# A change to a kernel

A Trainium2 kernel in Tile for eight cores. Each change is traced through the code before it is run; then its result is given, and at the end why.

## The inputs

From the reference program:

~~~python
kernel_name = 'mk_adj_resnorm_d2_adj_r2_60d248'
~~~

The reference program's inputs, by name, type and shape, before any split over the cores:

~~~text
x: bfloat16 [32, 256, 128]
adj: bfloat16 [32, 256, 256]
L0_gnn_w_se: bfloat16 [3, 128]
L0_gnn_b_se: bfloat16 [3]
L0_gnn_conv1_w: bfloat16 [128, 128, 1]
L0_gnn_bn1_g: bfloat16 [128]
L0_gnn_bn1_b: bfloat16 [128]
L0_gnn_bn1_m: bfloat16 [128]
L0_gnn_bn1_v: bfloat16 [128]
L0_gnn_conv2_w: bfloat16 [128, 128, 17]
L0_gnn_bn2_g: bfloat16 [128]
L0_gnn_bn2_b: bfloat16 [128]
L0_gnn_bn2_m: bfloat16 [128]
L0_gnn_bn2_v: bfloat16 [128]
L0_gnn_w_msg: bfloat16 [128, 128]
L0_gnn_b_msg: bfloat16 [128]
L0_gnn_w_ih: bfloat16 [384, 256]
L0_gnn_b_ih: bfloat16 [384]
L0_gnn_w_hh: bfloat16 [384, 128]
L0_gnn_b_hh: bfloat16 [384]
L1_gnn_eps: bfloat16 [1]
L1_gnn_W1: bfloat16 [128, 256]
L1_gnn_b1: bfloat16 [256]
L1_gnn_W2: bfloat16 [256, 128]
L1_gnn_b2: bfloat16 [128]
~~~

## The kernel

This version passes the check below.

~~~python
import concourse.bass as bass
from concourse import mybir
from concourse.libnrt import (
    PhysicalAddress,
    get_dma_mask_from_physical,
    logical_to_physical_core_id,
)
ACT = mybir.ActivationFunctionType
ALU = mybir.AluOpType
BF = mybir.dt.bfloat16
F32 = mybir.dt.float32
EPS = 1e-5
CHIP = [list(range(8))]
ET = mybir.EngineType
def input_shard_spec():
    R = ("core_a", "core_b", "hbm")
    return {"x": (R, None, None), "adj": (R, None, None)}
PRC = [10, 20, 20.4, 20.45]
PRH = [10.5, 20.5, 30.5, 40.5]
PRA = [7, 15]
class Plan:
    HOP = {"pe": 195.0, "act": 160.0, "dve": 155.0, "pool": 90.0}
    T0 = {"pe": 10000.0, "act": 11000.0, "dve": 11800.0, "pool": 11900.0}
    SAME = {"pe": 0.0, "act": 110.0, "dve": 125.0, "pool": 60.0}
    NBANK = 8
    def __init__(self):
        self.ops = []
        self.writer = {}
        self.avail = {}
    def load(self, key, t):
        self.avail[key] = t
    def op(self, eng, dur, fn, r=(), w=(), prio=0.0, alloc=(), free=()):
        i = len(self.ops)
        deps = set()
        ready = 0.0
        for k in r:
            if k in self.writer:
                deps.update(self.writer[k])
            elif k in self.avail:
                ready = max(ready, self.avail[k])
            else:
                raise KeyError(k)
        for k in w:
            self.writer.setdefault(k, []).append(i)
        self.ops.append(dict(eng=eng, dur=dur, fn=fn, deps=sorted(deps), ready=ready, prio=prio, alloc=tuple(alloc), free=tuple(free)))
        return i
    def run(self):
        ops = self.ops
        end = [None] * len(ops)
        start = [None] * len(ops)
        clock = dict(self.T0)
        todo = set(range(len(ops)))
        banks = {}
        freed = [0.0] * self.NBANK
        while todo:
            best = None
            for i in todo:
                o = ops[i]
                if any(end[d] is None for d in o["deps"]):
                    continue
                e = o["eng"]
                t = max(clock[e], o["ready"])
                for d in o["deps"]:
                    t = max(t, end[d] + (self.SAME[e] if ops[d]["eng"] == e else self.HOP[ops[d]["eng"]]))
                n = len(o["alloc"])
                if n:
                    fr = sorted(f for f in freed if f is not None)
                    if len(fr) < n:
                        continue
                    t = max(t, fr[n - 1])
                if best is None or (t, o["prio"], i) < best[0]:
                    best = ((t, o["prio"], i), e)
            assert best is not None, "no op can run"
            tmin, e = best[0][0], best[1]
            cand = []
            for i in todo:
                o = ops[i]
                if o["eng"] != e or any(end[d] is None for d in o["deps"]):
                    continue
                t = max(clock[e], o["ready"])
                for d in o["deps"]:
                    t = max(t, end[d] + (self.SAME[e] if ops[d]["eng"] == e else self.HOP[ops[d]["eng"]]))
                n = len(o["alloc"])
                if n:
                    fr = sorted(f for f in freed if f is not None)
                    if len(fr) < n:
                        continue
                    t = max(t, fr[n - 1])
                if t <= tmin + 60.0:
                    cand.append((o["prio"], i, t))
            _, i, t = min(cand)
            o = ops[i]
            start[i], end[i] = t, t + o["dur"]
            clock[e] = end[i]
            for k in o["alloc"]:
                j = min((f, j) for j, f in enumerate(freed) if f is not None)[1]
                banks[k] = j
                freed[j] = None
            for k in o["free"]:
                freed[banks.pop(k)] = end[i] + self.HOP[o["eng"]]
            todo.remove(i)
        return sorted(range(len(ops)), key=lambda i: (start[i], i)), start, end
def kernel(tc, ins, outs):
    nc = tc.nc
    out = outs[0]
    I = lambda n: ins[n][tuple(slice(None) for _ in ins[n].shape)]
    L0 = lambda n: I("L0_gnn_" + n)
    L1 = lambda n: I("L1_gnn_" + n)
    with (
        tc.sbuf_pool(name="const", bufs=1) as cp,
        tc.psum_pool(name="ps", bufs=8) as pp,
    ):
        g, v, act, pe, sp = nc.gpsimd, nc.vector, nc.scalar, nc.tensor, nc.sync
        T = {}
        def sb(name, shape, dt=BF):
            T[name] = cp.tile(shape, dt, name=name)
            return T[name]
        def psum(name, shape, dt=F32):
            T[name] = pp.tile(shape, dt, tag="ps", name=name)
            return T[name]
        w2n = sb("w2n", [128, 128 * 17])
        bn2 = sb("bn2", [128, 4])
        bn1 = sb("bn1", [128, 4])
        vb = sb("vb", [128, 8])
        wseT = sb("wseT", [128, 3])
        bseb = sb("bseb", [128, 3])
        c1n = sb("c1n", [128, 128])
        wmn = sb("wmn", [128, 128])
        W1 = sb("W1", [128, 256])
        W2 = sb("W2", [128, 2, 128])
        b2b = sb("b2b", [128, 128])
        epsb = sb("epsb", [128, 1])
        bmz = sb("bmz", [128, 128])
        e0 = sb("e0", [128, 128])
        ident = sb("ident", [128, 128])
        half = sb("half", [128, 128])
        cen = sb("cen", [128, 128])
        ncen = sb("ncen", [128, 128])
        fs = sb("fs", [128, 2], F32)
        gtok = sb("gtok", [128, 8, 128])
        hpad = sb("hpad", [128, 4, 272])
        every = sb("every", [128, 4, 8, 256])
        dummy = sb("dummy", [128, 1], F32)
        t2 = sb("t2", [128, 4], F32)
        t1 = sb("t1", [128, 4], F32)
        dg = sb("dg", [128, 128])
        xT1 = sb("xT", [128, 1, 1024])
        xTf = xT1[:, 0, :]
        xT = xTf.rearrange("p (b n) -> p b n", b=4)
        perm = sb("perm", [128, 2, 2, 128])
        G = sb("G", [128, 8, 128])
        F = sb("F", [128, 8, 128])
        nsq = sb("nsq", [128, 8], F32)
        s2 = sb("s2", [128, 8, 3], F32)
        cwT = sb("cwT", [128, 2, 128])
        w2T = sb("w2T", [128, 17, 128])
        wiT = sb("wiT", [128, 2, 384])
        whT1 = sb("whT", [128, 1, 384])
        whT = whT1[:, 0, :]
        adjT1 = sb("adjT", [128, 2, 1024])
        adjT = adjT1[:].rearrange("p u (b n) -> p u b n", b=4)
        vf = sb("vf", [128, 8], F32)
        hb = sb("hb", [128, 2], F32)
        ep1 = sb("ep1", [128, 1], F32)
        epsI = sb("epsI", [128, 128])
        W2c = sb("W2c", [128, 2, 128])
        b2c = sb("b2c", [128, 128])
        wmean = sb("wmean", [128, 3], F32)
        A = sb("A", [128, 4, 2, 256])
        ee = sb("ee", [128, 4, 2, 256])
        msg = sb("msg", [128, 4, 2, 128])
        xn = sb("xn", [128, 4, 256])
        xc = sb("xc", [128, 4, 256])
        x1 = sb("x1", [128, 4, 2, 128])
        x1b = sb("x1b", [128, 4, 2, 128])
        hT = sb("hT", [128, 4, 256])
        h1 = sb("h1", [128, 4, 2, 256])
        o = sb("o", [128, 4, 256])
        hn, tr, rh, tz, nn, q_, u_, w_ = (sb(n, [128, 4, 256]) for n in ("hn", "tr", "rh", "tz", "nn", "q_", "u_", "w_"))
        sq = sb("sq", [128, 8, 128], F32)
        st = sb("st", [128, 8, 2, 6], F32)
        mv = sb("mv", [128, 8, 2, 2], F32)
        rs = sb("rs", [128, 8, 2], F32)
        ve = sb("ve", [128, 8, 2], F32)
        nexp = sb("nexp", [128, 2], F32)
        ceps = sb("ceps", [128, 2], F32)
        def col(n):
            return n.rearrange("(p f) -> p f", f=1)
        order = tc.manual_schedule(engines={ET.PE, ET.Activation, ET.DVE, ET.Pool, ET.SP})
        order.__enter__()
        av = I("adj").rearrange("b n m -> (b n) m")
        act.dma_start(out=wseT[:], in_=L0("w_se").rearrange("k d -> d k"))
        sp.dma_start_transpose(out=xT1[:], in_=I("x").rearrange("b n d -> (b n) d"))
        g.dma_start(out=bseb[:], in_=L0("b_se").rearrange("(o k) -> o k", o=1).to_broadcast([128, 3]))
        act.dma_start(out=c1n[:], in_=L0("conv1_w").rearrange("o i k -> o (i k)"))
        g.dma_start(out=bn2[:, 0:1], in_=col(L0("bn2_v")))
        act.dma_start(out=wmn[:], in_=L0("w_msg"))
        v.memset(dummy[:], 0.0)
        act.activation(dummy[:], dummy[:], ACT.Exp)
        g.dma_start(out=bn2[:, 1:2], in_=col(L0("bn2_g")))
        sp.dma_start_transpose(out=adjT1[:, :, 0:512], in_=av[0:512, :])
        g.dma_start(out=bn1[:, 0:1], in_=col(L0("bn1_v")))
        act.dma_start(out=bn1[:, 1:2], in_=col(L0("bn1_g")))
        sp.dma_start(out=w2n[:], in_=L0("conv2_w").rearrange("o i k -> o (i k)"))
        act.dma_start(out=bn1[:, 2:3], in_=col(L0("bn1_m")))
        sp.dma_start_transpose(out=adjT1[:, :, 512:1024], in_=av[512:1024, :])
        act.dma_start(out=bn1[:, 3:4], in_=col(L0("bn1_b")))
        sp.dma_start_transpose(out=wiT[:], in_=L0("w_ih"))
        sp.dma_start_transpose(out=whT1[:], in_=L0("w_hh"))
        sp.dma_start(out=vb[:, 0:3], in_=L0("b_ih").rearrange("(g p) -> p g", p=128))
        sp.dma_start(out=vb[:, 3:6], in_=L0("b_hh").rearrange("(g p) -> p g", p=128))
        for j, n in ((2, "bn2_m"), (3, "bn2_b")):
            sp.dma_start(out=bn2[:, j : j + 1], in_=col(L0(n)))
        sp.dma_start(out=epsb[:], in_=L1("eps").rearrange("(o d) -> o d", o=1).to_broadcast([128, 1]))
        sp.dma_start(out=W1[:], in_=L1("W1"))
        sp.dma_start(out=W2[:], in_=L1("W2").rearrange("(j p) d -> p j d", p=128))
        sp.dma_start(out=vb[:, 6:8], in_=L1("b1").rearrange("(g p) -> p g", p=128))
        sp.dma_start(out=b2b[:], in_=L1("b2").rearrange("(o d) -> o d", o=1).to_broadcast([128, 128]))
        g.memset(ident[:], 0.0)
        g.affine_select(out=ident[:], in_=ident[:], compare_op=ALU.not_equal, fill=1.0, base=0, pattern=[[-1, 128]], channel_multiplier=1)
        v.memset(nexp[:], -0.5)
        v.memset(ceps[:, 0:1], (4 * EPS / 128) ** 0.5)
        v.memset(ceps[:, 1:2], (EPS / 128) ** 0.5)
        v.memset(bmz[:].bitcast(F32), 0.0)
        v.memset(gtok[:].rearrange("p a b -> p (a b)").bitcast(F32), 0.0)
        v.memset(hpad[:, :, 0:8], 0.0)
        v.memset(hpad[:, :, 264:272], 0.0)
        v.tensor_copy(e0[:], ident[:, 0:1].to_broadcast([128, 128]))
        v.tensor_reduce(out=fs[:, 0:1], in_=ident[:, 0:3], op=ALU.add, axis=mybir.AxisListType.X)
        v.tensor_reduce(out=fs[:, 1:2], in_=ident[:, 3:9], op=ALU.add, axis=mybir.AxisListType.X, negate=True)
        v.tensor_scalar(fs[:, 0:1], fs[:, 0:1], 2.0, None, op0=ALU.mult)
        ev = every[:].rearrange("p a b c -> p (a b c)").bitcast(F32)
        g.dma_start(out=bmz[0:1, :], in_=L0("b_msg").rearrange("(o d) -> o d", o=1))
        P = Plan()
        for k, t in dict(xT0=11750, xT1=11750, wse=11950, bse=12000, c1=12200, wm=12400, bn1=13400, adjT0=13300, adjT1=13300, adjT2=15900, adjT3=15900, bmz=13500,
                         bn2s=12800, w2=15000, wiT=16600, whT=16900, vb=17500, bn2r=17700, eps=18000, W1=18300, W2=18700, b2b=19500,
                         ident=11400, consts=12000).items():
            P.load(k, t)
        op = P.op
        def mm(out_, lhsT, rhs, s, e):
            pe.matmul(out_, lhsT=lhsT, rhs=rhs, start=s, stop=e)
        PEC = 0.515
        CP, CH = PRC, PRH
        def f_bn2():
            g.tensor_scalar(t2[:, 0:1], bn2[:, 0:1], EPS, None, op0=ALU.add)
            g.tensor_tensor(out=t2[:, 0:1], in0=t2[:, 0:1], in1=nexp[:, 0:1], op=ALU.pow)
        op("pool", 650, f_bn2, r=["bn2s"], w=["t2a"], prio=2)
        op("dve", 70, lambda: v.tensor_tensor(t2[:, 1:2], t2[:, 0:1], bn2[:, 1:2], op=ALU.mult), r=["t2a"], w=["t2b"], prio=2)
        op("dve", 163, lambda: v.tensor_scalar(dg[:], ident[:], t2[:, 1:2], None, op0=ALU.mult), r=["t2b", "ident"], w=["dg"], prio=2)
        op("dve", 70, lambda: v.tensor_tensor(t2[:, 2:3], t2[:, 1:2], bn2[:, 2:3], op=ALU.mult), r=["t2b", "bn2r"], w=["t2c"], prio=9)
        op("dve", 70, lambda: v.tensor_tensor(t2[:, 3:4], bn2[:, 3:4], t2[:, 2:3], op=ALU.subtract), r=["t2c"], w=["bias2"], prio=9)
        bias2 = t2[:, 3:4]
        op("pool", 650, lambda: (g.tensor_scalar(t1[:, 0:1], bn1[:, 0:1], EPS, None, op0=ALU.add), g.tensor_tensor(out=t1[:, 0:1], in0=t1[:, 0:1], in1=nexp[:, 0:1], op=ALU.pow)), r=["bn1"], w=["t1a"], prio=2)
        op("dve", 70, lambda: v.tensor_tensor(t1[:, 1:2], t1[:, 0:1], bn1[:, 1:2], op=ALU.mult), r=["t1a"], w=["t1b"], prio=2)
        op("dve", 70, lambda: v.tensor_tensor(t1[:, 2:3], t1[:, 1:2], bn1[:, 2:3], op=ALU.mult), r=["t1b"], w=["t1c"], prio=2)
        op("dve", 70, lambda: v.tensor_tensor(t1[:, 3:4], bn1[:, 3:4], t1[:, 2:3], op=ALU.subtract), r=["t1c"], w=["sc1"], prio=2)
        op("pool", 492, lambda: g.tensor_scalar(cen[:], ident[:], -1.0 / 128, None, op0=ALU.add), r=["consts"], w=["cen"], prio=50)
        op("pool", 492, lambda: g.tensor_scalar(ncen[:], cen[:], -1.0, None, op0=ALU.mult), r=["cen"], w=["ncen"], prio=50)
        op("pool", 492, lambda: g.tensor_scalar(half[:], ident[:], 0.5, None, op0=ALU.mult), r=["consts"], w=["half"], prio=50)
        def f():
            g.memset(perm[:], 0.0)
            g.affine_select(out=perm[:], in_=perm[:], compare_op=ALU.not_equal, fill=1.0, base=0, pattern=[[128, 2], [-1, 2], [-2, 128]], channel_multiplier=1)
        op("pool", 1000, f, r=["consts"], w=["perm"], prio=55)
        for c in range(4):
            op("pool", 881, lambda c=c: g.memset(ev[:, 1024 * c : 1024 * c + 1024], 0.0), r=["consts"], w=["every"], prio=60 + c)
        ccm = [None, None]
        def f():
            ccm[0] = tc.collective(replica_groups=CHIP, shared_outs=[every[:]], sems=4)
            ccm[1] = ccm[0].__enter__()
        op("pool", 1500, f, r=["every"], w=["cc"], prio=65)
        Gf = G[:].rearrange("p a b -> p (a b)")
        Ff = F[:].rearrange("p a b -> p (a b)")
        for h in range(2):
            sl = slice(4 * h, 4 * h + 4)
            def f(h=h):
                pse = psum(f"pse{h}", [128, 4, 3])
                for i in range(4):
                    c = (4 * h + i) * 128
                    mm(pse[:, i, :], xTf[:, c : c + 128], wseT[:], True, True)
            op("pe", 110, f, r=[f"xT{h}", "wse"], w=[f"pse{h}"], prio=1, alloc=[f"pse{h}"])
            op("dve", 95, lambda h=h, sl=sl: v.tensor_tensor(gtok[:, sl, 0:3], T[f"pse{h}"][:], bseb[:].unsqueeze(1).to_broadcast([128, 4, 3]), op=ALU.add),
               r=[f"pse{h}", "bse"], w=[f"gs{h}"], prio=1, free=[f"pse{h}"])
            op("dve", 80, lambda sl=sl: v.tensor_tensor(s2[:, sl], gtok[:, sl, 0:3], gtok[:, sl, 0:3], op=ALU.mult), r=[f"gs{h}"], w=[f"s2{h}"], prio=1)
            op("dve", 80, lambda sl=sl: v.tensor_tensor(gtok[:, sl, 3:6], gtok[:, sl, 0:3], gtok[:, sl, 0:3], op=ALU.mult), r=[f"gs{h}"], w=[f"hi{h}"], prio=1)
            op("dve", 80, lambda sl=sl: v.tensor_tensor(gtok[:, sl, 6:9], s2[:, sl], gtok[:, sl, 3:6], op=ALU.subtract), r=[f"s2{h}", f"hi{h}"], w=[f"lo{h}"], prio=1)
            op("dve", 90, lambda sl=sl: v.tensor_reduce(out=nsq[:, sl], in_=s2[:, sl], op=ALU.add, axis=mybir.AxisListType.X, negate=True), r=[f"s2{h}"], w=[f"nsq{h}"], prio=1.5)
            def f(h=h):
                pgt = psum(f"pgt{h}", [128, 512], BF)
                for i in range(4):
                    pe.transpose(pgt[:, i * 128 : i * 128 + 128], gtok[:, 4 * h + i, :], ident[:])
            op("pe", 430, f, r=[f"gs{h}", f"hi{h}", f"lo{h}"], w=[f"pgt{h}"], prio=1, alloc=[f"pgt{h}"])
            op("dve", 330, lambda h=h: v.tensor_copy(Gf[:, 512 * h : 512 * h + 512], T[f"pgt{h}"][:]), r=[f"pgt{h}"], w=[f"G{h}", f"_G{h}"], prio=1)
            op("act", 478, lambda h=h: act.activation(Ff[:, 512 * h : 512 * h + 512], T[f"pgt{h}"][:], ACT.Identity, bias=fs[:, 1:2], scale=fs[:, 0:1]),
               r=[f"pgt{h}", f"_G{h}", "consts"], w=[f"F{h}"], prio=1, free=[f"pgt{h}"])
        def f():
            pc = psum("pc", [128, 256], BF)
            pe.transpose(pc[:, 0:128], c1n[:], ident[:])
            pe.transpose(pc[:, 128:256], wmn[:], ident[:])
        op("pe", 215, f, r=["c1", "wm"], w=["pc"], prio=1.8, alloc=["pc"])
        op("dve", 200, lambda: v.tensor_copy(cwT[:].rearrange("p a b -> p (a b)"), T["pc"][:]), r=["pc"], w=["cwT"], prio=1.8, free=["pc"])
        w2v = w2n[:].rearrange("o (i k) -> o i k", k=17)
        for j in range(5):
            ks = list(range(4 * j, min(17, 4 * j + 4)))
            def f(j=j, ks=ks):
                p = psum(f"pw{j}", [128, len(ks), 128])
                for i, k in enumerate(ks):
                    mm(p[:, i, :], w2v[:, :, k], dg[:], True, True)
            op("pe", 108 * len(ks), f, r=["w2", "dg"], w=[f"pw{j}"], prio=4, alloc=[f"pw{j}"])
            ng = 128 * len(ks)
            dst = w2T[:, ks[0] : ks[-1] + 1, :].rearrange("p a b -> p (a b)")
            if j % 2 == 0:
                op("act", 60 + ng, lambda j=j, dst=dst: act.copy(dst, T[f"pw{j}"][:].rearrange("p a b -> p (a b)")), r=[f"pw{j}"], w=[f"w2T{j}"], prio=4, free=[f"pw{j}"])
            else:
                op("dve", 66 + 1.04 * ng, lambda j=j, dst=dst: v.tensor_copy(dst, T[f"pw{j}"][:].rearrange("p a b -> p (a b)")), r=[f"pw{j}"], w=[f"w2T{j}"], prio=4, free=[f"pw{j}"])
        op("dve", 163, lambda: (v.tensor_scalar(ep1[:], epsb[:], 1.0, None, op0=ALU.add), v.tensor_scalar(epsI[:], ident[:], ep1[:], None, op0=ALU.mult)), r=["eps"], w=["epsI"], prio=9)
        op("dve", 300, lambda: (v.tensor_copy(vf[:], vb[:]), v.tensor_tensor(hb[:], vf[:, 0:2], vf[:, 3:5], op=ALU.add), v.tensor_scalar(hb[:], hb[:], 0.5, None, op0=ALU.mult)), r=["vb"], w=["vf"], prio=9)
        def f():
            v.tensor_reduce(out=wmean[:, 0:2], in_=W2[:], op=ALU.add, axis=mybir.AxisListType.X)
            v.tensor_reduce(out=wmean[:, 2:3], in_=b2b[:], op=ALU.add, axis=mybir.AxisListType.X)
        op("dve", 500, f, r=["W2", "b2b"], w=["wmn"], prio=30)
        op("dve", 70, lambda: v.tensor_scalar(wmean[:], wmean[:], 1.0 / 128, None, op0=ALU.mult), r=["wmn"], w=["wmn2"], prio=30)
        def f():
            for j in range(2):
                v.tensor_scalar(W2c[:, j, :], W2[:, j, :], wmean[:, j : j + 1], None, op0=ALU.subtract)
            v.tensor_scalar(b2c[:], b2b[:], wmean[:, 2:3], None, op0=ALU.subtract)
        op("dve", 490, f, r=["wmn2"], w=["W2c"], prio=30)
        AP_ = PRA
        for h in range(2):
            bs = slice(2 * h, 2 * h + 2)
            pr = AP_[h]
            def f(h=h, bs=bs):
                p = psum(f"p1{h}", [128, 2, 256])
                mm(p[:], cwT[:, 0, :], xT[:, bs, :], True, True)
            op("pe", 512 * PEC, f, r=["cwT", f"xT{h}"], w=[f"p1{h}"], prio=pr, alloc=[f"p1{h}"])
            op("act", 670, lambda h=h, bs=bs: act.activation(
                hpad[:, bs, 8:264], T[f"p1{h}"][:],
                ACT.Relu, bias=t1[:, 3:4], scale=t1[:, 1:2]), r=[f"p1{h}", "sc1"], w=[f"hp{h}"], prio=pr, free=[f"p1{h}"])
            def f(h=h):
                p = psum(f"pm{h}", [128, 4, 128])
                mm(p[:], e0[:], bmz[:].unsqueeze(1).to_broadcast([128, 4, 128]), True, False)
                for i in range(4):
                    mm(p[:, i, :], xT[:, 2 * h + i // 2, (i % 2) * 128 : (i % 2) * 128 + 128], cwT[:, 1, :], False, i == 3)
            op("pe", 1024 * PEC, f, r=["cwT", f"xT{h}", "bmz", "consts"], w=[f"pm{h}"], prio=pr, alloc=[f"pm{h}"])
            op("dve", 598, lambda h=h, bs=bs: v.tensor_scalar(msg[:, bs].rearrange("p a b c -> p (a b c)"), T[f"pm{h}"][:].rearrange("p a b -> p (a b)"), 0.0, None, op0=ALU.max),
               r=[f"pm{h}"], w=[f"msg{h}"], prio=pr, free=[f"pm{h}"])
            for b in (2 * h, 2 * h + 1):
                def f(b=b):
                    p = psum(f"pd{b}", [128, 2, 256])
                    for u in range(2):
                        mm(p[:, u, :], F[:, b * 2 + u, :], G[:, b * 2 : b * 2 + 2, :], True, True)
                op("pe", 512 * PEC, f, r=[f"F{h}", f"G{h}"], w=[f"pd{b}"], prio=pr, alloc=[f"pd{b}"])
                for u in range(2):
                    op("act", 358, lambda b=b, u=u: act.activation(ee[:, b, u, :], T[f"pd{b}"][:, u, :], ACT.Exp, bias=nsq[:, b * 2 + u : b * 2 + u + 1], scale=1.0),
                       r=[f"pd{b}", f"nsq{h}"], w=[f"e{b}"], prio=pr, free=[f"pd{b}"] if u else [])
                op("dve", 335, lambda b=b: v.tensor_tensor(A[:, b], ee[:, b], adjT[:, :, b, :], op=ALU.mult), r=[f"e{b}", f"adjT{b}"], w=[f"A{b}"], prio=pr)
                def f(b=b):
                    for u in range(2):
                        d = adjT[:, u, b, u * 128 : u * 128 + 128]
                        g.tensor_tensor(out=d, in0=d, in1=epsI[:], op=ALU.add)
                op("pool", 762, f, r=[f"A{b}", "epsI"], w=[f"adjI{b}"], prio=20)
                def f(b=b):
                    p = psum(f"pn{b}", [128, 256])
                    for u in range(2):
                        mm(p[:], msg[:, b, u, :], A[:, b, u, :], u == 0, u == 1)
                op("pe", 512 * PEC, f, r=[f"A{b}", f"msg{h}"], w=[f"pn{b}"], prio=pr, alloc=[f"pn{b}"])
                op("dve", 330, lambda b=b: v.tensor_copy(xn[:, b, :], T[f"pn{b}"][:]), r=[f"pn{b}"], w=[f"xn{b}"], prio=pr, free=[f"pn{b}"])
        R, Z, N = slice(0, 128), slice(128, 256), slice(256, 384)
        def ln(b, key, pair, eps, j, dst, wkey, pr):
            i = 2 * b + j
            op("act", 250, lambda: act.activation(sq[:, i, :], T[pair[1]][:], ACT.Square, scale=128.0 ** -0.5, bias=ceps[:, j : j + 1], accum_out=ve[:, i, 1:2]),
               r=[pair[1]], w=[key + "s1"], prio=pr)
            op("dve", 198, lambda: v.bn_stats(out=st[:, i, 0, :], in_=T[pair[0]][:]), r=[pair[0]], w=[key + "st"], prio=pr)
            op("dve", 75, lambda: v.bn_aggr(out=mv[:, i, 0, :], in_=st[:, i, 0, :]), r=[key + "st"], w=[key + "s0"], prio=pr)
            op("dve", 70, lambda: v.tensor_scalar(ve[:, i, 0:1], mv[:, i, 0, 1:2], eps, None, op0=ALU.add), r=[key + "s0"], w=[key + "v0"], prio=pr)
            op("pool", 664, lambda: g.tensor_tensor(out=rs[:, i, :], in0=ve[:, i, :], in1=nexp[:], op=ALU.pow), r=[key + "v0", key + "s1"], w=[key + "rs"], prio=pr)
            op("dve", 258, lambda: v.tensor_scalar(dst(0), T[pair[0]][:], rs[:, i, 0:1], None, op0=ALU.mult), r=[key + "rs", pair[0]], w=[wkey], prio=pr, free=[pair[0]])
            op("act", 251, lambda: act.mul(dst(1), T[pair[1]][:], rs[:, i, 1:2]), r=[key + "rs", pair[1]], w=[wkey], prio=pr, free=[pair[1]])
        send = {}
        for b in range(4):
            h = b // 2
            pc_, pr = CP[b], CH[b]
            xg, xng, xcg = xT[:, b, :], xn[:, b, :], xc[:, b, :]
            def f(b=b):
                p = psum(f"p2{b}", [128, 256])
                mm(p[:], ident[:], xT[:, b, :], True, False)
            op("pe", 256 * PEC, f, r=[f"xT{h}"], w=[f"c{b}_0"], prio=pc_, alloc=[f"p2{b}"])
            prev = f"c{b}_0"
            for j in range(6):
                ks = list(range(3 * j, min(17, 3 * j + 3)))
                def f(b=b, ks=ks):
                    for k in ks:
                        mm(T[f"p2{b}"][:], w2T[:, k, :], hpad[:, b, k : k + 256], False, k == 16)
                cur = f"c{b}_{j + 1}"
                op("pe", 256 * PEC * len(ks), f, r=[prev, f"hp{h}"] + [f"w2T{k // 4}" for k in ks], w=[cur], prio=pc_)
                prev = cur
            op("act", 358, lambda b=b: act.activation(
                xc[:, b, :], T[f"p2{b}"][:],
                ACT.Relu, bias=bias2, scale=1.0), r=[prev, "bias2"], w=[f"xc{b}"], prio=pr, free=[f"p2{b}"])
            def f(b=b, xg=xg):
                p = psum(f"phn{b}", [128, 256])
                mm(p[:], whT[:, N], xg, True, True)
            op("pe", 256 * PEC, f, r=["whT", f"xT{h}"], w=[f"phn{b}"], prio=pc_, alloc=[f"phn{b}"])
            op("act", 358, lambda b=b: act.activation(hn[:, b, :], T[f"phn{b}"][:], ACT.Identity, bias=vf[:, 5:6], scale=1.0), r=[f"phn{b}", "vf"], w=[f"hn{b}"], prio=pr, free=[f"phn{b}"])
            for nm, sl in (("r", R), ("z", Z)):
                def f(b=b, nm=nm, sl=sl, xg=xg, xng=xng):
                    p = psum(f"p{nm}{b}", [128, 256])
                    mm(p[:], whT[:, sl], xg, True, False)
                    mm(p[:], wiT[:, 1, sl], xng, False, False)
                op("pe", 512 * PEC, f, r=["whT", "wiT", f"xT{h}", f"xn{b}"], w=[f"g{nm}{b}"], prio=pr, alloc=[f"p{nm}{b}"])
                def f(b=b, nm=nm, sl=sl, xcg=xcg):
                    mm(T[f"p{nm}{b}"][:], wiT[:, 0, sl], xcg, False, True)
                op("pe", 256 * PEC, f, r=[f"g{nm}{b}", f"xc{b}"], w=[f"g2{nm}{b}"], prio=pr)
            op("act", 358, lambda b=b: act.activation(tr[:, b, :], T[f"pr{b}"][:], ACT.Tanh, bias=hb[:, 0:1], scale=0.5), r=[f"g2r{b}", "vf"], w=[f"tr{b}"], prio=pr, free=[f"pr{b}"])
            op("act", 358, lambda b=b: act.activation(tz[:, b, :], T[f"pz{b}"][:], ACT.Tanh, bias=hb[:, 1:2], scale=0.5), r=[f"g2z{b}", "vf"], w=[f"tz{b}"], prio=pr + .1, free=[f"pz{b}"])
            op("dve", 335, lambda b=b: v.scalar_tensor_tensor(rh[:, b, :], in0=tr[:, b, :], scalar=1.0, in1=hn[:, b, :], op0=ALU.add, op1=ALU.mult), r=[f"tr{b}", f"hn{b}"], w=[f"rh{b}"], prio=pr)
            def f(b=b, xng=xng, xcg=xcg):
                p = psum(f"pnn{b}", [128, 256])
                mm(p[:], wiT[:, 1, N], xng, True, False)
                mm(p[:], wiT[:, 0, N], xcg, False, False)
            op("pe", 512 * PEC, f, r=["wiT", f"xc{b}", f"xn{b}"], w=[f"gn{b}"], prio=pr + .1, alloc=[f"pnn{b}"])
            op("pe", 256 * PEC, lambda b=b: mm(T[f"pnn{b}"][:], half[:], rh[:, b, :], False, True), r=[f"gn{b}", f"rh{b}", "half"], w=[f"g2n{b}"], prio=pr)
            op("act", 358, lambda b=b: act.activation(nn[:, b, :], T[f"pnn{b}"][:], ACT.Tanh, bias=vf[:, 2:3], scale=1.0), r=[f"g2n{b}"], w=[f"nn{b}"], prio=pr, free=[f"pnn{b}"])
            op("dve", 335, lambda b=b, xg=xg: v.scalar_tensor_tensor(q_[:, b, :], in0=tz[:, b, :], scalar=3.0, in1=xg, op0=ALU.add, op1=ALU.mult), r=[f"tz{b}"], w=[f"q{b}"], prio=pr + .2)
            op("dve", 135, lambda b=b: v.tensor_scalar(u_[:, b, :], tz[:, b, :], -1.0, None, op0=ALU.add), r=[f"tz{b}"], w=[f"u{b}"], prio=pr + .1)
            op("dve", 202, lambda b=b: v.tensor_tensor(w_[:, b, :], u_[:, b, :], nn[:, b, :], op=ALU.mult), r=[f"u{b}", f"nn{b}"], w=[f"w{b}"], prio=pr)
            for i in range(2):
                cs = slice(i * 128, i * 128 + 128)
                def f(b=b, i=i, cs=cs):
                    p = psum(f"py{b}{i}", [128, 128])
                    mm(p[:], q_[:, b, cs], cen[:], True, False)
                    mm(p[:], w_[:, b, cs], ncen[:], False, True)
                op("pe", 256 * PEC, f, r=[f"q{b}", f"w{b}", "cen", "ncen"], w=[f"py{b}{i}"], prio=pr, alloc=[f"py{b}{i}"])
            ln(b, f"l1{b}", [f"py{b}0", f"py{b}1"], 4 * EPS, 0, lambda i, b=b: x1[:, b, i, :], f"x1{b}", pr)
            op("pool", 623, lambda b=b: g.tensor_tensor(out=x1b[:, b], in0=x1[:, b], in1=b2c[:].unsqueeze(1).to_broadcast([128, 2, 128]), op=ALU.add), r=[f"x1{b}", "W2c"], w=[f"x1b{b}"], prio=pr)
            def f(b=b):
                p = psum(f"ph{b}", [128, 256])
                for u in range(2):
                    mm(p[:], x1[:, b, u, :], adjT[:, u, b, :], u == 0, u == 1)
            op("pe", 512 * PEC, f, r=[f"x1{b}", f"adjI{b}"], w=[f"ph{b}"], prio=pr, alloc=[f"ph{b}"])
            op("act", 358, lambda b=b: act.copy(hT[:, b, :], T[f"ph{b}"][:]), r=[f"ph{b}"], w=[f"hT{b}"], prio=pr, free=[f"ph{b}"])
            for j in range(2):
                def f(b=b, j=j):
                    p = psum(f"pf{b}{j}", [128, 256])
                    mm(p[:], W1[:, 128 * j : 128 * j + 128], hT[:, b, :], True, True)
                op("pe", 256 * PEC, f, r=[f"hT{b}", "W1"], w=[f"pf{b}{j}"], prio=pr, alloc=[f"pf{b}{j}"])
            op("act", 358, lambda b=b: act.activation(h1[:, b, 0, :], T[f"pf{b}0"][:], ACT.Relu, bias=vf[:, 6:7], scale=1.0), r=[f"pf{b}0", "vf"], w=[f"h1{b}0"], prio=pr, free=[f"pf{b}0"])
            op("dve", 392, lambda b=b: v.tensor_scalar(h1[:, b, 1, :], T[f"pf{b}1"][:], vf[:, 7:8], 0.0, op0=ALU.add, op1=ALU.max), r=[f"pf{b}1", "vf"], w=[f"h1{b}1"], prio=pr, free=[f"pf{b}1"])
            for t in range(2):
                def f(b=b, t=t):
                    p = psum(f"po{b}{t}", [128, 128])
                    mm(p[:], perm[:, 0, t, :], x1b[:, b, 0, :], True, False)
                    mm(p[:], perm[:, 1, t, :], x1b[:, b, 1, :], False, False)
                op("pe", 256 * PEC, f, r=[f"x1b{b}", "perm"], w=[f"pp{b}{t}"], prio=pr + .05, alloc=[f"po{b}{t}"])
                def f(b=b, t=t):
                    for j in range(2):
                        mm(T[f"po{b}{t}"][:], h1[:, b, j, :].rearrange("d (p t) -> d t p", t=2)[:, t, :], W2c[:, j, :], False, j == 1)
                op("pe", 256 * PEC, f, r=[f"pp{b}{t}", f"h1{b}0", f"h1{b}1", "W2c"], w=[f"po{b}{t}"], prio=pr)
            ln(b, f"l2{b}", [f"po{b}0", f"po{b}1"], EPS, 1, lambda i, b=b: o[:, b, i * 128 : i * 128 + 128], f"o{b}", pr)
            op("pool", 600, lambda b=b: send[0](b), r=[f"o{b}", "cc"], w=[f"send{b}"], prio=pr + 1)
        seq, start, end = P.run()
        ov = out.rearrange("(r b) (p t) d -> b p r (t d)", r=8, p=128)
        def do_send(c):
            cc = ccm[1]
            for arm in tc.SwitchCoreId([ET.Pool], n=512):
                r = arm.logical % 8
                base = arm.logical - r
                n4 = arm.node_id_4
                phys = [logical_to_physical_core_id((base + k) % 128, n4, trn_type="TRN2") for k in range(8)]
                masks = [get_dma_mask_from_physical(p, phys[0]) for p in phys]
                if r == 0:
                    if c == 0:
                        cc.wait_entry_barrier(synchronizes=[every[:]])
                    cc.wait_inc(cc.sems[c], sum(m.bit_count() for m in masks[1:]), acquire=[every[:, c]])
                else:
                    pa = PhysicalAddress.from_phys(phys[0])
                    cc.remote_dma(every[:, c, r, :], o[:, c, :], remote_sem=cc.sems[c], pid=pa.pnc, routing_id=pa.rid, dma_engine_mask=masks[r])
            act.dma_start(out=out[c].rearrange("(p t) d -> p (t d)", t=2), in_=o[:, c])
            sp.dma_start(out=ov[c][:, 1:8, :], in_=every[:, c, 1:8, :])
        send[0] = do_send
        for i in seq:
            P.ops[i]["fn"]()
        ccm[0].__exit__(None, None, None)
        order.__exit__(None, None, None)
~~~

## The check

Each version is built for the chip and then run in the instruction-level simulator with its race detector on. The run must end, and the outputs must be finite and agree with the reference within bounds. A version can fail by a data race, a semaphore race, a deadlock, NaN or inf, wrong values, a read of memory that it has not written, or a refusal by the build. The simulator fills memory that was never written with NaN and refuses most reads of bytes that still belong to an earlier tile. Tile gives a tile its slot at its first write; tiles of one tag take their slots in the order in which the code first writes them, while other ready work may be reordered; a deadlock over slots is found when the kernel is built. The race detector takes semaphore waits and drains, with what follows from them, as order. Queue order serves between TensorE's matmuls and transposes, except in the row-tile case below; on another engine it does not order a compute instruction's write after an earlier compute instruction's read, whatever the distance. It also counts as data races, when nothing orders them, two engines on one PSUM bank and 32-partition quadrant, reads included; two matmuls from different row tiles of one tiling mode into one bank and quadrant; and two Pool instructions in which different Q7 cores both read or both write the same 16 partitions, the cores being counted from each operand's start partition. A wait on an engine's compute instruction covers its earlier compute instructions. Most reads of SBUF or PSUM bytes last written under another tensor's name are refused, padding included.

## Change 1, to the kernel above

~~~diff
--- before.py
+++ after.py
@@ -18,6 +18,7 @@
 PRC = [10, 20, 20.4, 20.45]
 PRH = [10.5, 20.5, 30.5, 40.5]
 PRA = [7, 15]
+YD = [True, True, True, False]
 class Plan:
     HOP = {"pe": 195.0, "act": 160.0, "dve": 155.0, "pool": 90.0}
     T0 = {"pe": 10000.0, "act": 11000.0, "dve": 11800.0, "pool": 11900.0}
@@ -130,14 +131,13 @@
         W2 = sb("W2", [128, 2, 128])
         b2b = sb("b2b", [128, 128])
         epsb = sb("epsb", [128, 1])
-        bmz = sb("bmz", [128, 128])
-        e0 = sb("e0", [128, 128])
+        bmb = sb("bmb", [128, 128])
         ident = sb("ident", [128, 128])
         half = sb("half", [128, 128])
         cen = sb("cen", [128, 128])
         ncen = sb("ncen", [128, 128])
         fs = sb("fs", [128, 2], F32)
-        gtok = sb("gtok", [128, 8, 128])
+        gtok = sb("gtok", [128, 4, 3, 32])
         hpad = sb("hpad", [128, 4, 272])
         every = sb("every", [128, 4, 8, 256])
         dummy = sb("dummy", [128, 1], F32)
@@ -148,10 +148,13 @@
         xTf = xT1[:, 0, :]
         xT = xTf.rearrange("p (b n) -> p b n", b=4)
         perm = sb("perm", [128, 2, 2, 128])
-        G = sb("G", [128, 8, 128])
-        F = sb("F", [128, 8, 128])
+        G = sb("G", [128, 2, 2, 128])
+        F = sb("F", [128, 2, 128])
+        warm = sb("warm", [128, 512])
+        mtmp = sb("mtmp", [128, 2, 512])
+        yy = sb("yy", [128, 4, 256])
         nsq = sb("nsq", [128, 8], F32)
-        s2 = sb("s2", [128, 8, 3], F32)
+        s2 = sb("s2", [128, 4, 3, 3], F32)
         cwT = sb("cwT", [128, 2, 128])
         w2T = sb("w2T", [128, 17, 128])
         wiT = sb("wiT", [128, 2, 384])
@@ -221,18 +224,17 @@
         v.memset(nexp[:], -0.5)
         v.memset(ceps[:, 0:1], (4 * EPS / 128) ** 0.5)
         v.memset(ceps[:, 1:2], (EPS / 128) ** 0.5)
-        v.memset(bmz[:].bitcast(F32), 0.0)
-        v.memset(gtok[:].rearrange("p a b -> p (a b)").bitcast(F32), 0.0)
+        v.memset(gtok[:].rearrange("p a b c -> p (a b c)").bitcast(F32), 0.0)
         v.memset(hpad[:, :, 0:8], 0.0)
         v.memset(hpad[:, :, 264:272], 0.0)
-        v.tensor_copy(e0[:], ident[:, 0:1].to_broadcast([128, 128]))
-        v.tensor_reduce(out=fs[:, 0:1], in_=ident[:, 0:3], op=ALU.add, axis=mybir.AxisListType.X)
-        v.tensor_reduce(out=fs[:, 1:2], in_=ident[:, 3:9], op=ALU.add, axis=mybir.AxisListType.X, negate=True)
+        idf = ident[:].rearrange("p (i f) -> p i f", f=32)
+        v.tensor_reduce(out=fs[:, 0:1], in_=idf[:, :, 0:3], op=ALU.add, axis=mybir.AxisListType.XY)
+        v.tensor_reduce(out=fs[:, 1:2], in_=idf[:, :, 3:9], op=ALU.add, axis=mybir.AxisListType.XY, negate=True)
         v.tensor_scalar(fs[:, 0:1], fs[:, 0:1], 2.0, None, op0=ALU.mult)
         ev = every[:].rearrange("p a b c -> p (a b c)").bitcast(F32)
-        g.dma_start(out=bmz[0:1, :], in_=L0("b_msg").rearrange("(o d) -> o d", o=1))
+        g.dma_start(out=bmb[:], in_=L0("b_msg").rearrange("(o d) -> o d", o=1).to_broadcast([128, 128]))
         P = Plan()
-        for k, t in dict(xT0=11750, xT1=11750, wse=11950, bse=12000, c1=12200, wm=12400, bn1=13400, adjT0=13300, adjT1=13300, adjT2=15900, adjT3=15900, bmz=13500,
+        for k, t in dict(xT0=11750, xT1=11750, wse=11950, bse=12000, c1=12200, wm=12400, bn1=13400, adjT0=13300, adjT1=13300, adjT2=15900, adjT3=15900, bmb=14500,
                          bn2s=12800, w2=15000, wiT=16600, whT=16900, vb=17500, bn2r=17700, eps=18000, W1=18300, W2=18700, b2b=19500,
                          ident=11400, consts=12000).items():
             P.load(k, t)
@@ -268,30 +270,28 @@
             ccm[0] = tc.collective(replica_groups=CHIP, shared_outs=[every[:]], sems=4)
             ccm[1] = ccm[0].__enter__()
         op("pool", 1500, f, r=["every"], w=["cc"], prio=65)
-        Gf = G[:].rearrange("p a b -> p (a b)")
-        Ff = F[:].rearrange("p a b -> p (a b)")
-        for h in range(2):
-            sl = slice(4 * h, 4 * h + 4)
-            def f(h=h):
-                pse = psum(f"pse{h}", [128, 4, 3])
-                for i in range(4):
-                    c = (4 * h + i) * 128
-                    mm(pse[:, i, :], xTf[:, c : c + 128], wseT[:], True, True)
-            op("pe", 110, f, r=[f"xT{h}", "wse"], w=[f"pse{h}"], prio=1, alloc=[f"pse{h}"])
-            op("dve", 95, lambda h=h, sl=sl: v.tensor_tensor(gtok[:, sl, 0:3], T[f"pse{h}"][:], bseb[:].unsqueeze(1).to_broadcast([128, 4, 3]), op=ALU.add),
-               r=[f"pse{h}", "bse"], w=[f"gs{h}"], prio=1, free=[f"pse{h}"])
-            op("dve", 80, lambda sl=sl: v.tensor_tensor(s2[:, sl], gtok[:, sl, 0:3], gtok[:, sl, 0:3], op=ALU.mult), r=[f"gs{h}"], w=[f"s2{h}"], prio=1)
-            op("dve", 80, lambda sl=sl: v.tensor_tensor(gtok[:, sl, 3:6], gtok[:, sl, 0:3], gtok[:, sl, 0:3], op=ALU.mult), r=[f"gs{h}"], w=[f"hi{h}"], prio=1)
-            op("dve", 80, lambda sl=sl: v.tensor_tensor(gtok[:, sl, 6:9], s2[:, sl], gtok[:, sl, 3:6], op=ALU.subtract), r=[f"s2{h}", f"hi{h}"], w=[f"lo{h}"], prio=1)
-            op("dve", 90, lambda sl=sl: v.tensor_reduce(out=nsq[:, sl], in_=s2[:, sl], op=ALU.add, axis=mybir.AxisListType.X, negate=True), r=[f"s2{h}"], w=[f"nsq{h}"], prio=1.5)
-            def f(h=h):
-                pgt = psum(f"pgt{h}", [128, 512], BF)
-                for i in range(4):
-                    pe.transpose(pgt[:, i * 128 : i * 128 + 128], gtok[:, 4 * h + i, :], ident[:])
-            op("pe", 430, f, r=[f"gs{h}", f"hi{h}", f"lo{h}"], w=[f"pgt{h}"], prio=1, alloc=[f"pgt{h}"])
-            op("dve", 330, lambda h=h: v.tensor_copy(Gf[:, 512 * h : 512 * h + 512], T[f"pgt{h}"][:]), r=[f"pgt{h}"], w=[f"G{h}", f"_G{h}"], prio=1)
-            op("act", 478, lambda h=h: act.activation(Ff[:, 512 * h : 512 * h + 512], T[f"pgt{h}"][:], ACT.Identity, bias=fs[:, 1:2], scale=fs[:, 0:1]),
-               r=[f"pgt{h}", f"_G{h}", "consts"], w=[f"F{h}"], prio=1, free=[f"pgt{h}"])
+        def f():
+            pse = psum("pse", [128, 4, 3, 3])
+            for b in range(4):
+                for i in range(3):
+                    c = b * 256 + (i % 2) * 128
+                    mm(pse[:, b, i, :], xTf[:, c : c + 128], wseT[:], True, True)
+        op("pe", 160, f, r=["xT0", "wse"], w=["pse"], prio=1, alloc=["pse"])
+        sv = gtok[:, :, :, 0:3]
+        op("dve", 110, lambda: v.tensor_tensor(gtok[:, :, :, 0:3].rearrange("p a b c -> p (a b) c"), T["pse"][:].rearrange("p a b c -> p (a b) c"), bseb[:].unsqueeze(1).to_broadcast([128, 12, 3]), op=ALU.add),
+           r=["pse", "bse"], w=["gs"], prio=1, free=["pse"])
+        op("dve", 100, lambda: v.tensor_tensor(s2[:], gtok[:, :, :, 0:3], gtok[:, :, :, 0:3], op=ALU.mult), r=["gs"], w=["s2"], prio=1)
+        op("dve", 100, lambda: v.tensor_tensor(gtok[:, :, :, 3:6], gtok[:, :, :, 0:3], gtok[:, :, :, 0:3], op=ALU.mult), r=["gs"], w=["hi"], prio=1)
+        op("dve", 100, lambda: v.tensor_tensor(gtok[:, :, :, 6:9], s2[:], gtok[:, :, :, 3:6], op=ALU.subtract), r=["s2", "hi"], w=["lo"], prio=1)
+        op("dve", 100, lambda: v.tensor_reduce(out=nsq[:].rearrange("p (a b) -> p a b", b=2), in_=s2[:, :, 0:2, :], op=ALU.add, axis=mybir.AxisListType.X, negate=True), r=["s2"], w=["nsq"], prio=1.5)
+        def f():
+            pgt = psum("pgt", [128, 2, 2, 128], BF)
+            for h in range(2):
+                for w in range(2):
+                    pe.transpose(pgt[:, h, w, :], gtok[:, 2 * h : 2 * h + 2, w : w + 2, :].rearrange("p a b c -> p a (b c)"), ident[:])
+        op("pe", 430, f, r=["gs", "hi", "lo"], w=["pgt"], prio=1, alloc=["pgt"])
+        op("dve", 330, lambda: v.tensor_copy(G[:].rearrange("p a b c -> p (a b c)"), T["pgt"][:].rearrange("p a b c -> p (a b c)")), r=["pgt"], w=["G", "_G"], prio=1)
+        op("act", 420, lambda: act.activation(F[:], T["pgt"][:, :, 0, :], ACT.Identity, bias=fs[:, 1:2], scale=fs[:, 0:1]), r=["pgt", "_G", "consts"], w=["F"], prio=1, free=["pgt"])
         def f():
             pc = psum("pc", [128, 256], BF)
             pe.transpose(pc[:, 0:128], c1n[:], ident[:])
@@ -337,21 +337,25 @@
                 ACT.Relu, bias=t1[:, 3:4], scale=t1[:, 1:2]), r=[f"p1{h}", "sc1"], w=[f"hp{h}"], prio=pr, free=[f"p1{h}"])
             def f(h=h):
                 p = psum(f"pm{h}", [128, 4, 128])
-                mm(p[:], e0[:], bmz[:].unsqueeze(1).to_broadcast([128, 4, 128]), True, False)
                 for i in range(4):
-                    mm(p[:, i, :], xT[:, 2 * h + i // 2, (i % 2) * 128 : (i % 2) * 128 + 128], cwT[:, 1, :], False, i == 3)
-            op("pe", 1024 * PEC, f, r=["cwT", f"xT{h}", "bmz", "consts"], w=[f"pm{h}"], prio=pr, alloc=[f"pm{h}"])
-            op("dve", 598, lambda h=h, bs=bs: v.tensor_scalar(msg[:, bs].rearrange("p a b c -> p (a b c)"), T[f"pm{h}"][:].rearrange("p a b -> p (a b)"), 0.0, None, op0=ALU.max),
-               r=[f"pm{h}"], w=[f"msg{h}"], prio=pr, free=[f"pm{h}"])
+                    mm(p[:, i, :], xT[:, 2 * h + i // 2, (i % 2) * 128 : (i % 2) * 128 + 128], cwT[:, 1, :], True, True)
+            op("pe", 512 * PEC, f, r=["cwT", f"xT{h}"], w=[f"pm{h}"], prio=pr, alloc=[f"pm{h}"])
+            op("dve", 598, lambda h=h: v.tensor_tensor(mtmp[:, h].rearrange("p (a b) -> p a b", b=128), T[f"pm{h}"][:], bmb[:].unsqueeze(1).to_broadcast([128, 4, 128]), op=ALU.add),
+               r=[f"pm{h}", "bmb"], w=[f"mt{h}"], prio=pr, free=[f"pm{h}"])
+            op("dve", 200, lambda h=h, bs=bs: v.tensor_scalar(msg[:, bs].rearrange("p a b c -> p (a b c)"), mtmp[:, h], 0.0, None, op0=ALU.max),
+               r=[f"mt{h}"], w=[f"msg{h}"], prio=pr)
+            def f(h=h):
+                ps = [psum(f"pd{2 * h + i // 2}{i % 2}", [128, 256]) for i in range(4)]
+                for w in range(2):
+                    for i in range(4):
+                        k = slice(32 * i, 32 * i + 32)
+                        n = (i % 2) ^ w
+                        mm(ps[i][:, 128 * n : 128 * n + 128], F[k, h, :], G[k, h, w, :], True, True)
+            op("pe", 300, f, r=["F", "G"], w=[f"pd{h}"], prio=pr, alloc=[f"pd{2 * h + i // 2}{i % 2}" for i in range(4)])
             for b in (2 * h, 2 * h + 1):
-                def f(b=b):
-                    p = psum(f"pd{b}", [128, 2, 256])
-                    for u in range(2):
-                        mm(p[:, u, :], F[:, b * 2 + u, :], G[:, b * 2 : b * 2 + 2, :], True, True)
-                op("pe", 512 * PEC, f, r=[f"F{h}", f"G{h}"], w=[f"pd{b}"], prio=pr, alloc=[f"pd{b}"])
                 for u in range(2):
-                    op("act", 358, lambda b=b, u=u: act.activation(ee[:, b, u, :], T[f"pd{b}"][:, u, :], ACT.Exp, bias=nsq[:, b * 2 + u : b * 2 + u + 1], scale=1.0),
-                       r=[f"pd{b}", f"nsq{h}"], w=[f"e{b}"], prio=pr, free=[f"pd{b}"] if u else [])
+                    op("act", 358, lambda b=b, u=u: act.activation(ee[:, b, u, :], T[f"pd{b}{u}"][:], ACT.Exp, bias=nsq[:, b * 2 + u : b * 2 + u + 1], scale=1.0),
+                       r=[f"pd{h}", "nsq"], w=[f"e{b}"], prio=pr, free=[f"pd{b}{u}"])
                 op("dve", 335, lambda b=b: v.tensor_tensor(A[:, b], ee[:, b], adjT[:, :, b, :], op=ALU.mult), r=[f"e{b}", f"adjT{b}"], w=[f"A{b}"], prio=pr)
                 def f(b=b):
                     for u in range(2):
@@ -383,7 +387,7 @@
             def f(b=b):
                 p = psum(f"p2{b}", [128, 256])
                 mm(p[:], ident[:], xT[:, b, :], True, False)
-            op("pe", 256 * PEC, f, r=[f"xT{h}"], w=[f"c{b}_0"], prio=pc_, alloc=[f"p2{b}"])
+            op("pe", 256 * PEC, f, r=[f"xT{h}", f"hp{h}", "w2T0"], w=[f"c{b}_0"], prio=pc_, alloc=[f"p2{b}"])
             prev = f"c{b}_0"
             for j in range(6):
                 ks = list(range(3 * j, min(17, 3 * j + 3)))
@@ -423,13 +427,18 @@
             op("dve", 335, lambda b=b, xg=xg: v.scalar_tensor_tensor(q_[:, b, :], in0=tz[:, b, :], scalar=3.0, in1=xg, op0=ALU.add, op1=ALU.mult), r=[f"tz{b}"], w=[f"q{b}"], prio=pr + .2)
             op("dve", 135, lambda b=b: v.tensor_scalar(u_[:, b, :], tz[:, b, :], -1.0, None, op0=ALU.add), r=[f"tz{b}"], w=[f"u{b}"], prio=pr + .1)
             op("dve", 202, lambda b=b: v.tensor_tensor(w_[:, b, :], u_[:, b, :], nn[:, b, :], op=ALU.mult), r=[f"u{b}", f"nn{b}"], w=[f"w{b}"], prio=pr)
+            if YD[b]:
+                op("dve", 202, lambda b=b: v.tensor_tensor(yy[:, b, :], q_[:, b, :], w_[:, b, :], op=ALU.subtract), r=[f"q{b}", f"w{b}"], w=[f"y{b}"], prio=pr)
             for i in range(2):
                 cs = slice(i * 128, i * 128 + 128)
                 def f(b=b, i=i, cs=cs):
                     p = psum(f"py{b}{i}", [128, 128])
-                    mm(p[:], q_[:, b, cs], cen[:], True, False)
-                    mm(p[:], w_[:, b, cs], ncen[:], False, True)
-                op("pe", 256 * PEC, f, r=[f"q{b}", f"w{b}", "cen", "ncen"], w=[f"py{b}{i}"], prio=pr, alloc=[f"py{b}{i}"])
+                    if YD[b]:
+                        mm(p[:], yy[:, b, cs], cen[:], True, True)
+                    else:
+                        mm(p[:], q_[:, b, cs], cen[:], True, False)
+                        mm(p[:], w_[:, b, cs], ncen[:], False, True)
+                op("pe", (128 if YD[b] else 256) * PEC, f, r=[f"y{b}", "cen"] if YD[b] else [f"q{b}", f"w{b}", "cen", "ncen"], w=[f"py{b}{i}"], prio=pr, alloc=[f"py{b}{i}"])
             ln(b, f"l1{b}", [f"py{b}0", f"py{b}1"], 4 * EPS, 0, lambda i, b=b: x1[:, b, i, :], f"x1{b}", pr)
             op("pool", 623, lambda b=b: g.tensor_tensor(out=x1b[:, b], in0=x1[:, b], in1=b2c[:].unsqueeze(1).to_broadcast([128, 2, 128]), op=ALU.add), r=[f"x1{b}", "W2c"], w=[f"x1b{b}"], prio=pr)
             def f(b=b):
~~~

### Trace

1. The diff, hunk by hunk.
- `YD` is a list of four flags.
- `bmz`/`e0` go, and `bmb` [128,128] replaces them. `gtok` becomes [128,4,3,32].
- `G` becomes [128,2,2,128], `F` [128,2,128] and `s2` [128,4,3,3]. `warm`, `mtmp` and `yy` are added.
- The setup memsets and the `fs` reductions are rewritten over `idf` [128,4,32], and `b_msg` is loaded by broadcast.
- The two-half chain `pse`→`gtok`→`pgt`→`G`,`F` becomes a single chain with tags `pse` and `pgt`.
- The `pm` bias moves from PE to DVE through `mtmp`. `pd` becomes four tiles per half, written by K=32 matmuls.
- `c{b}_0` gains dependencies on `hp` and `w2T0`.
- `yy = q_ - w_` for b=0..2 feeds a single `cen` matmul.

2. Names removed. `e0`, `bmz`, `Gf` and `Ff` were used only in removed lines. The `bmz` key leaves the load table together with its reader, and `bmb` enters. `sv` and `warm` are never used, and nothing reads the bytes of `warm`. Nothing printed makes an untouched tile a fault.

3. Who writes `gtok` before the transposes? The memset covers 4·3·32 = 384 bf16, or 192 fp32 words. Columns 0:3, 3:6 and 6:9 of every block are then filled by `gs`, `hi` and `lo`. Columns 9:32 stay zero, so no NaN enters the 32-row contraction.

4. `pse` by hand. For b=0, i=0,1,2 gives c=0,128,0; for b=3 it gives 768,896,768. Block 2 thus repeats token group 0. Reads reach `xTf` column 895+128 = 1023. The key `xT0` stands for the whole `xT1` DMA, issued before the plan runs. The output is 36 fp32 in one bank; each matmul has start set and its own three columns, so clearing bits loses no data. The bias add pairs [128,12,3] with [128,12,3].

5. DVE shapes. The squares use [128,4,3,3] on each side, which is three free dimensions; the strides 96,32,1 of `gtok` would even fold to 12×32. `nsq` reads `s2[:, :, 0:2, :]`, reduces the last axis and writes [128,4,2], so element b*2+u is the negated squared norm of group u of graph b. The output is fp32, so accumulation is not low precision.

6. Transposes. `gtok[:, 2*h:2*h+2, w:w+2, :]` gives [128,2,64] with steps 96 and 1: 128 columns, giving 128 output rows. Output `pgt[:, h, w, :]` is 128 unit-step bf16 from a 256-byte boundary, so each pair the Trainium skill's PSUM page describes is an aligned word. The whole tile is 1024 bytes, one bank. Is an operand with two free dimensions accepted as the transposed one? The builder's check is not printed. The pattern has one partition dimension and two element steps, which the hardware encoding holds. This remains a modest unknown.

7. Row meaning. Row 32i+f belongs to graph 2h+i//2 and block w+(i%2). With w=0, rows 0,32,64,96 start groups u=0,1,0,1. With w=1 they start blocks 1,2,1,2, which are groups 1,0,1,0. So n=(i%2)^w is right: i=0,w=1 gives n=1; i=3,w=1 gives block 2, n=0.

8. `fs`. `idf[:, :, 0:3]` summed over XY is 1 exactly where p%32 is 0..2, and doubling gives scale 2. Rows with p%32 in 3..8 get bias −1 and scale 0; the rest are zero. F times G is therefore 2·s_u·s_n minus (hi+lo) of n, and `nsq` supplies the other norm. This is the same distance as before.

9. `pgt` is read by DVE and ACT in the same bank. The `F` op carries `_G` in its reads, so it comes after the DVE copy in program order, and Tile serializes the two engines on a bank. No collision follows.

10. Row tiles and banks. Is there a bank that two row tiles write? `ps[i]` is a separate tile for each i under tag `ps`, and PSUM tiles are padded to one bank. `mm(ps[i][:, 128*n:...], F[k, h, :], G[k, h, w, :], True, True)` always sends row tile i into bank `ps[i]`: i=0 w=0 columns 0:128, w=1 columns 128:256; i=3 w=0 columns 128:256, w=1 columns 0:128. The second start clears only written-bits, and the first half's data stays. Both halves of 256 columns are written before the exp. Against an earlier occupant of the bank, the first write waits for that tile's reader, which itself waited for the earlier matmul. After it, the next occupant waits for the exp.

11. Operand placement. Starts are 0/32/64/96 for both lhsT and rhs, matching; the Trainium skill's TensorE page lists these four starts and a measured four-tile K=32 form. Output starts at partition 0 with 128 columns. Whether the builder wants an explicit position for 96 is not printed, so that is left as risk.

12. Exp. `ee[:, b, u, :]` reads `pd{b}{u}` and frees it; all four tiles have one reader each. Matmuls complete in program order, so a wait on i's w=1 matmul covers its w=0 one.

13. Slots: 8 banks, and `pd{h}` takes four at once. Does the planner get stuck? The four are freed by ACT ops that need no bank. While `pd1` waits, possible holders include `p20..p23` and `pr`/`pz` of graphs 0 and 1. Those release through `xc`, which needs only `w2T*`. The `pw{j}` ops have prio 4 and are ready at 15000, before `whT` at 16900 admits `pr`; `c{b}_0` now also waits for `w2T0`, which keeps banks open for `pw`. `pr2`, `pz2` need `xn2`, after `pd1`, so they do not block it.

14. Does the emitted order respect the plan's banks? Each bank's interval is disjoint (`freed[j] = None` until the free), and the sequence is sorted by start, so every first write has a freeing op earlier in the stream. No slot cycle appears.

15. `pm`. Each of four matmuls now starts and stops alone on its own 128 columns. `mtmp[:, h]` viewed [128,4,128] receives PSUM plus `bmb`, with one PSUM input, which the PSUM page allows. `bmb` is fully written by the broadcast DMA, same form as `bseb`. The relu reads `mtmp` through key `mt{h}`. One extra bf16 rounding is small.

16. `yy`. q−w was formed as q·cen + w·ncen with ncen=−cen, so (q−w)·cen is equal apart from one rounding. `y{b}` reads both keys; `yy[:, 3]` is never read because `YD[3]` is False. The LN inputs keep their scale.

17. `c{b}_0` only starts later; the accumulation group in its bank is otherwise unchanged. Space: `warm`, `mtmp` and `yy` add 5 KiB, while `gtok`, `G` and `F` shrink by nearly 4 KiB, and `bmz`/`e0` merge into one; growth is negligible.

18. Weighing. No fault is found in order, values, banks or coverage. The riskiest new access is the row-tiled `pd` group; it closes on `ps = [psum(f"pd{2 * h + i // 2}{i % 2}", [128, 256]) for i in range(4)]`, which gives each row tile its own bank. What remains is builder acceptance of the two-dimensional transpose operand and of partition 96. The forecast is a pass.

Verdict before the run: it passes the check (chance of passing: 80 in 100).

### Result

The version was refused by the build.

~~~text
AssertionError: matmul: the stationary operand (lhsT) lowers to [[384, 128], [96, 2], [1, 64]], which must be a [K, M] pattern with exactly one free dimension (got 3 dims including the partition dim); slice or rearrange lhsT so its free dims merge (the compiler back end: "RHS AP can only have one free dimension")
~~~

## Trying a fix

The message's [[384, 128], [96, 2], [1, 64]] is the data operand of `pe.transpose`, which serves as lhsT: `gtok` has a row of 4*3*32 = 384 elements. The changed line slices `gtok[:, 2 * h : 2 * h + 2, w : w + 2, :]`: two graphs 96 apart, each with two blocks of 32 that merge to 64. Since 96 is not 64, `(b c)` and the graph dimension stay separate, giving two free dimensions where one is allowed. A repair can supply 128 adjacent columns per window. Per half, the block order A0 B0 A1 B1 A0 B0 does so: blocks 0-3 and 2-5 are the windows, with the opposite group in each row tile. It keeps 384 columns and four transposes. The matmul columns, `nsq` order and `pd` names must follow that order. The other printed lhsT operands have one free dimension.

~~~diff
--- before.py
+++ after.py
@@ -138,5 +138,5 @@
         ncen = sb("ncen", [128, 128])
         fs = sb("fs", [128, 2], F32)
-        gtok = sb("gtok", [128, 4, 3, 32])
+        gtok = sb("gtok", [128, 2, 6, 32])
         hpad = sb("hpad", [128, 4, 272])
         every = sb("every", [128, 4, 8, 256])
@@ -155,5 +155,5 @@
         yy = sb("yy", [128, 4, 256])
         nsq = sb("nsq", [128, 8], F32)
-        s2 = sb("s2", [128, 4, 3, 3], F32)
+        s2 = sb("s2", [128, 2, 6, 3], F32)
         cwT = sb("cwT", [128, 2, 128])
         w2T = sb("w2T", [128, 17, 128])
@@ -272,9 +272,9 @@
         op("pool", 1500, f, r=["every"], w=["cc"], prio=65)
         def f():
-            pse = psum("pse", [128, 4, 3, 3])
-            for b in range(4):
-                for i in range(3):
-                    c = b * 256 + (i % 2) * 128
-                    mm(pse[:, b, i, :], xTf[:, c : c + 128], wseT[:], True, True)
+            pse = psum("pse", [128, 2, 6, 3])
+            for h in range(2):
+                for i in range(6):
+                    c = (2 * h + i % 2) * 256 + ((i // 2) % 2) * 128
+                    mm(pse[:, h, i, :], xTf[:, c : c + 128], wseT[:], True, True)
         op("pe", 160, f, r=["xT0", "wse"], w=["pse"], prio=1, alloc=["pse"])
         sv = gtok[:, :, :, 0:3]
@@ -284,10 +284,10 @@
         op("dve", 100, lambda: v.tensor_tensor(gtok[:, :, :, 3:6], gtok[:, :, :, 0:3], gtok[:, :, :, 0:3], op=ALU.mult), r=["gs"], w=["hi"], prio=1)
         op("dve", 100, lambda: v.tensor_tensor(gtok[:, :, :, 6:9], s2[:], gtok[:, :, :, 3:6], op=ALU.subtract), r=["s2", "hi"], w=["lo"], prio=1)
-        op("dve", 100, lambda: v.tensor_reduce(out=nsq[:].rearrange("p (a b) -> p a b", b=2), in_=s2[:, :, 0:2, :], op=ALU.add, axis=mybir.AxisListType.X, negate=True), r=["s2"], w=["nsq"], prio=1.5)
+        op("dve", 100, lambda: v.tensor_reduce(out=nsq[:].rearrange("p (a b) -> p a b", b=4), in_=s2[:, :, 0:4, :], op=ALU.add, axis=mybir.AxisListType.X, negate=True), r=["s2"], w=["nsq"], prio=1.5)
         def f():
             pgt = psum("pgt", [128, 2, 2, 128], BF)
             for h in range(2):
                 for w in range(2):
-                    pe.transpose(pgt[:, h, w, :], gtok[:, 2 * h : 2 * h + 2, w : w + 2, :].rearrange("p a b c -> p a (b c)"), ident[:])
+                    pe.transpose(pgt[:, h, w, :], gtok[:, h, 2 * w : 2 * w + 4, :].rearrange("p b c -> p (b c)"), ident[:])
         op("pe", 430, f, r=["gs", "hi", "lo"], w=["pgt"], prio=1, alloc=["pgt"])
         op("dve", 330, lambda: v.tensor_copy(G[:].rearrange("p a b c -> p (a b c)"), T["pgt"][:].rearrange("p a b c -> p (a b c)")), r=["pgt"], w=["G", "_G"], prio=1)
@@ -346,14 +346,14 @@
                r=[f"mt{h}"], w=[f"msg{h}"], prio=pr)
             def f(h=h):
-                ps = [psum(f"pd{2 * h + i // 2}{i % 2}", [128, 256]) for i in range(4)]
+                ps = [psum(f"pd{2 * h + i % 2}{i // 2}", [128, 256]) for i in range(4)]
                 for w in range(2):
                     for i in range(4):
                         k = slice(32 * i, 32 * i + 32)
-                        n = (i % 2) ^ w
+                        n = (i // 2) ^ w
                         mm(ps[i][:, 128 * n : 128 * n + 128], F[k, h, :], G[k, h, w, :], True, True)
-            op("pe", 300, f, r=["F", "G"], w=[f"pd{h}"], prio=pr, alloc=[f"pd{2 * h + i // 2}{i % 2}" for i in range(4)])
+            op("pe", 300, f, r=["F", "G"], w=[f"pd{h}"], prio=pr, alloc=[f"pd{2 * h + i % 2}{i // 2}" for i in range(4)])
             for b in (2 * h, 2 * h + 1):
                 for u in range(2):
-                    op("act", 358, lambda b=b, u=u: act.activation(ee[:, b, u, :], T[f"pd{b}{u}"][:], ACT.Exp, bias=nsq[:, b * 2 + u : b * 2 + u + 1], scale=1.0),
+                    op("act", 358, lambda b=b, u=u: act.activation(ee[:, b, u, :], T[f"pd{b}{u}"][:], ACT.Exp, bias=nsq[:, 4 * (b // 2) + 2 * u + b % 2 : 4 * (b // 2) + 2 * u + b % 2 + 1], scale=1.0),
                        r=[f"pd{h}", "nsq"], w=[f"e{b}"], prio=pr, free=[f"pd{b}{u}"])
                 op("dve", 335, lambda b=b: v.tensor_tensor(A[:, b], ee[:, b], adjT[:, :, b, :], op=ALU.mult), r=[f"e{b}", f"adjT{b}"], w=[f"A{b}"], prio=pr)
~~~

Each transpose now takes four adjacent blocks of 32, one free dimension of 128. Row tile i holds graph 2h+i%2 and group i//2; window 1 holds the other group, so `(i // 2) ^ w` and the new `nsq` column match. Sizes, keys and durations stay, so the plan changes at most in which freed bank each name takes. The build stopped at the transposes, so the four-bank `pd` matmuls from partition 96 and the slot order remain untested; these are the main risks. Chance of passing: 77 in 100.

The patched version passed the check.

The run confirms that the reordered `gtok` builds, and that the whole patched version agrees with the reference within bounds; it was not run on a chip. It also passes the start at partition 96 and the four-bank `pd` group, though no run tested a hunk alone. The patch cures the fault for the check and gives up no part of the change. No further place needs mending: `sv` and `warm` are merely unused.

## Why change 1 failed

The deciding rule is stated by the message: a matmul's lhsT is a [K, M] pattern with exactly one free dimension. It reaches a transpose because the Trainium skill's TensorE page gives a transpose as `out = in.T @ identity` and a matmul as `lhsT.T @ rhs`, so the data is the stationary operand. Before the change the transpose took `gtok[:, 4 * h + i, :]`, a single run of 128.

On a chip. The build refuses this version, so no program exists and nothing reaches a chip.

The trace in hindsight. Step 6 met the deciding line, wrote its strides as "steps 96 and 1", and then let it stand: "The pattern has one partition dimension and two element steps, which the hardware encoding holds." That inferred the limit of a stationary operand from the general operand encoding, without asking which matmul operand the transposed data is. The printed code gives a hint: every other lhsT has one free dimension (`w2v[:, :, k]` a strided one), while a moving operand of the original kernel, `bmz[:].unsqueeze(1).to_broadcast([128, 4, 128])`, has two. The step named the unknown, but step 18, which listed it among what remained, still forecast a pass.

Step 17's sums hold: per partition `warm`, `mtmp` and `yy` add 1024 + 2048 + 2048 = 5120 bytes, and `gtok`, `G` and `F` shrink by 1280 + 1024 + 1536 = 3840. Step 13 is too narrow where it says that `xc` "needs only `w2T*`": the `xc` op also reads `bias2`, its accumulation group reads `hp{h}`, and `phn{b}` takes a bank too; the refusal does not turn on this. Two slips are also harmless. Step 1 calls `pse` and `pgt` tags, but they are names of tiles under the tag `ps`. Step 15 counts "One extra bf16 rounding", but the sum is rounded once, into `mtmp`, and the `max` with 0.0 of a bf16 value is exact. What steps 10 and 11 rest on holds: the patched version renumbers the graphs and groups of the row tiles, but still gives each row tile its own bank and the same start partitions, and it passes.

To carry over. When a change gives a matmul's lhsT or a transpose's data operand a multi-dimensional slice, compute whether its free dimensions merge into one step; a block taken from each of two wider rows (64 of 96) does not merge, and the build refuses it.
